# A change to a kernel

A Trainium2 kernel in raw Bass. Each change is traced through the code before it is run; then its result is given, and at the end why.

## The inputs

From the reference program:

~~~python
kernel_name = 'mk_seq_postln_d1_jaxref_r8_f17f9a'
_drawn_inputs = setup_inputs
def setup_inputs(seed: int=0):
    np.random.seed(seed)
    _w = jnp.asarray
    def _L0_attn_setup():
        import jax, jax.numpy as jnp
        import numpy as np
        H, KV, HD, HID = (32, 8, 128, 512)
        THETA, FACTOR, HI_FF, LO_FF, ORIG_MAX = (500000.0, 8.0, 4.0, 1.0, 1024)
        def _llama3_inv_freq():
            inv = 1.0 / THETA ** (np.arange(0, HD, 2, dtype=np.float64) / HD)
            wavelen = 2.0 * np.pi / inv
            low_wl = ORIG_MAX / LO_FF
            high_wl = ORIG_MAX / HI_FF
            smooth = (ORIG_MAX / wavelen - LO_FF) / (HI_FF - LO_FF)
            scaled = np.where(wavelen > low_wl, inv / FACTOR, inv)
            mid = (wavelen <= low_wl) & (wavelen >= high_wl)
            scaled = np.where(mid, (1 - smooth) * inv / FACTOR + smooth * inv, scaled)
            return scaled.astype(np.float32)
        def _rope_cos_sin(T):
            inv = _llama3_inv_freq()
            pos = np.arange(T, dtype=np.float32)
            freqs = pos[:, None] * inv[None, :]
            emb = np.concatenate([freqs, freqs], axis=-1)
            return (jnp.asarray(np.cos(emb)), jnp.asarray(np.sin(emb)))
        def _rotate_half(x):
            x1, x2 = jnp.split(x, 2, axis=-1)
            return jnp.concatenate([-x2, x1], axis=-1)
        key = jax.random.key(seed)
        ks = jax.random.split(key, 5)
        s = 1.0 / np.sqrt(HID)
        return {'x': jax.random.normal(ks[0], (1, 256, HID), jnp.float32), 'wq': jax.random.normal(ks[1], (HID, H * HD), jnp.float32) * s, 'wk': jax.random.normal(ks[2], (HID, KV * HD), jnp.float32) * s, 'wv': jax.random.normal(ks[3], (HID, KV * HD), jnp.float32) * s, 'wo': jax.random.normal(ks[4], (H * HD, HID), jnp.float32) * s}
    _L0_attn_in = _L0_attn_setup()
    def _L0_ffn_setup():
        import jax, jax.numpy as jnp
        import numpy as np
        RMS_EPS = 1e-05
        key = jax.random.key(seed)
        k1, k2, k3, k4 = jax.random.split(key, 4)
        B, S, H, I = (1, 256, 512, 1792)
        x = jax.random.normal(k1, (B, S, H), dtype=jnp.float32)
        ln_w = jnp.ones((H,), dtype=jnp.float32)
        gate_w = jax.random.normal(k2, (I, H), dtype=jnp.float32) * 0.02
        up_w = jax.random.normal(k3, (I, H), dtype=jnp.float32) * 0.02
        down_w = jax.random.normal(k4, (H, I), dtype=jnp.float32) * 0.02
        return {'x': x, 'ln_w': ln_w, 'gate_w': gate_w, 'up_w': up_w, 'down_w': down_w}
    _L0_ffn_in = _L0_ffn_setup()
    _d = {'L0_attn_x': _L0_attn_in['x'], 'L0_attn_wq': _L0_attn_in['wq'], 'L0_attn_wk': _L0_attn_in['wk'], 'L0_attn_wv': _L0_attn_in['wv'], 'L0_attn_wo': _L0_attn_in['wo'], 'L0_ffn_ln_w': _L0_ffn_in['ln_w'], 'L0_ffn_gate_w': _L0_ffn_in['gate_w'], 'L0_ffn_up_w': _L0_ffn_in['up_w'], 'L0_ffn_down_w': _L0_ffn_in['down_w']}
    _x0 = _d['L0_attn_x']
    _d['L0_attn_x'] = jax.random.normal(jax.random.fold_in(jax.random.key(seed), 1), (1, 1024, 512), dtype=_x0.dtype)
    del _x0
    return _d
def setup_inputs(seed=0):
    import zlib
    import numpy as np
    out = dict(_drawn_inputs(seed))
    spreads = {'L0_ffn_ln_w': (1.0, 0.2)}
    factors = {}
    for name, (base, spread) in spreads.items():
        noise = np.random.default_rng([zlib.crc32(name.encode()), seed]).standard_normal(out[name].shape)
        drawn = base * np.exp(spread * noise) if base else spread * noise
        out[name] = jnp.asarray(drawn.astype(out[name].dtype))
    for name, factor in factors.items():
        out[name] = (out[name] * factor).astype(out[name].dtype)
    return out
~~~

## The kernel

This version passes the check below. Parts that the changes do not touch are left out, as marked.

~~~python
from contextlib import ExitStack
import concourse.bass as bass
from concourse import mybir
F32 = mybir.dt.float32
F32R = mybir.dt.float32r
BF16 = mybir.dt.bfloat16
ALU = mybir.AluOpType
ACT = mybir.ActivationFunctionType
AX = mybir.AxisListType
P = 128
HEADS, KV_HEADS, HD = 32, 8, 128
T, HID, INTER = 1024, 512, 1792
REP = HEADS // KV_HEADS
NT = T // P
NC = HID // P
HALF = T // 2
HT = NT // 2
GROUPS = KV_HEADS
PAIRS = INTER // (2 * P)
LN_EPS = 1e-5
RMS_EPS = 1e-5
SCALAR_TILES = NT - 1
EARLY_TILES = 2
WARM_UP = 9
MASKED = 3.0e38
QB = P // 4
PITCH = (4, 7)
# ... lines 28 to 34 stand in the diff
        "head": REP, "pt0": REP * 2, "pt1": REP * 3,
        "x": REP * 4 + 6,
        "copy": REP * 2 + 4,
        "split": REP * 2 + 2,
        "y": REP * NT,
        "rope": REP * 2 + 2,
        "rot0": REP + 1, "rot1": REP + 1,
        "product": REP * 4 + 4,
        "recip": REP * 2,
        "pv0": REP, "pv1": REP,
        "wq": REP, "wo": REP, "wkv": 2,
        "stats": 0,
    }
    def __init__(self):
        self.n = dict.fromkeys(self.PER, 0)
        self.marks = {}
        self.group = 0
    def __getitem__(self, kind):
        return self.n[kind] + self.PER[kind] * self.group
    def at(self, kind, local):
        return local + self.PER[kind] * self.group
    def mark(self, name, kind):
        self.marks[name] = (kind, self.n[kind])
    def marked(self, name):
        return self.at(*self.marks[name])
    def add(self, kind, count=1):
        self.n[kind] += count
    def enter(self, group):
        self.group = group
    def leave(self, iterations):
        self.group = 0
        for kind, per in self.PER.items():
            self.n[kind] += per * (iterations - 1)
        for name, (kind, local) in self.marks.items():
            self.marks[name] = (kind, local + self.PER[kind] * (iterations - 1))
def products(kind, half):
# ... lines 71 to 105 stand in the diff
    width = P * (i + 1)
    if width <= 512:
        return [(0, 0, width)]
    return [(0, 0, width // 2), (512, width // 2, width // 2)]
def layer_kernel(nc, x, x_t, wq, wk, wv, wo, ln_w, gate_t, up_t, down_t, cos_t, sin_t, out):
    x_v = x.rearrange("b (i p) d -> p (b i) d", p=P)
    out_v = out.rearrange("b (i p) d -> p (b i) d", p=P)
    wq_v = wq.rearrange("(c p) n -> p c n", p=P)
    wk_v = wk.rearrange("(c p) n -> p c n", p=P)
    wv_v = wv.rearrange("(c p) n -> p c n", p=P)
    ln_w_v = ln_w.rearrange("(c p) -> p c", p=P)
    x_t_v = x_t.rearrange("(c p) t -> p c t", p=P)
    gate_v = gate_t.rearrange("(c p) i -> p c i", p=P)
    up_v = up_t.rearrange("(c p) i -> p c i", p=P)
    down_v = down_t.rearrange("(n p) k -> p n k", p=P)
    with ExitStack() as ctx:
        def sb(name, shape, dt=F32):
            return ctx.enter_context(nc.sbuf_tensor(name, [P] + shape, dt))
# ... lines 124 to 126 left out
        xT_hi, xT_lo = sb("xT_hi", [NC, T], F32R), sb("xT_lo", [NC, T], F32R)
# ... lines 128 to 132 left out
        V_hi, V_lo = sb("V_hi", [NT, HD], F32R), sb("V_lo", [NT, HD], F32R)
# ... lines 134 to 136 left out
        wq_raw, wq_hi, wq_lo = sb("wq_raw", [NC, HD]), sb("wq_hi", [NC, HD], F32R), sb("wq_lo", [NC, HD], F32R)
        wkvo_raw = sb("wkvo_raw", [NC, HD])
        wkv_hi, wkv_lo = sb("wkv_hi", [NC, HD], F32R), sb("wkv_lo", [NC, HD], F32R)
        wo_hi, wo_lo = sb("wo_hi", [2, HID], F32R), sb("wo_lo", [2, HID], F32R)
# ... lines 141 to 145 left out
        ln_w_sb = sb("ln_w_sb", [NC])
# ... lines 147 to 152 left out
        def flat(tensor):
            dims = "abc"[:len(tensor.shape) - 1]
            return tensor[:] if len(dims) == 1 else tensor[:].rearrange(f"p {' '.join(dims)} -> p ({' '.join(dims)})")
        def part(tensor, at, shape):
            size = shape[0] * shape[1]
            return flat(tensor)[:, at:at + size].rearrange("p (a b) -> p a b", b=shape[1])
        gT = [part(t, 0, (NC, 2 * P)) for t in (Q_hi, Q_lo)]
        uT = [part(t, T, (NC, 2 * P)) for t in (K_hi, K_lo)]
        dT = [part(t, 0, (2, HID)) for t in (K_hi, K_lo)]
        act = [part(t[0], 0, (2, T)) for t in (PT_hi, PT_lo)]
        gate_raw, up_raw = part(turned[0], 0, (NC, 2 * P)), part(cos_sb, 0, (NC, 2 * P))
        nx = [flat(turned[1])[:, k * HID:(k + 1) * HID] for k in range(NT - 1)] + [sin_sb[:, 0:HID]]
        down_raw = part(probs, 0, (2, HID))
        xT_raw = part(y, 0, (NC, T))
        start_c = part(turned[1], 0, (2, HALF))
        S = ctx.enter_context(nc.psum_tensor("S", [P, 2, T], F32))
        ACC = ctx.enter_context(nc.psum_tensor("ACC", [P, 4, HALF], F32))
        xbank = [[S[:, c // 2, (c % 2) * HALF:(c % 2 + 1) * HALF] for c in range(NC)],
                 [ACC[:, c] for c in range(NC)]]
        def of_tiles(tensor, tiles, key=None):
            half, first, count = tiles[0] // HT, tiles[0] % HT, len(tiles)
            units = tensor[half][:].rearrange("p a (n i) -> p a n i", i=QB)
            if key is not None:
                at = first * PITCH[half] + key
                return units[:, :, at:at + (count - 1) * PITCH[half] + 1:PITCH[half], :]
            rows, at = tiles[-1] + 1, first * PITCH[half]
            if count == 1:
                return units[:, :, at:at + rows, :].rearrange("p a r i -> p a (r i)")
            whole = units[:, :, at:at + count * PITCH[half], :].rearrange("p a (u r) i -> p a u (r i)", u=count)
# ... lines 182 to 188 left out
        wq_in, wkv_in, wo_in = sem("wq_in"), sem("wkv_in"), sem("wo_in")
# ... lines 190 to 203 left out
        x_done = sem("x_done")
        copy_done = sem("copy_done")
        split_hi_done = sem("split_hi_done")
        split_done = sem("split_done")
# ... lines 208 to 214 left out
        rope_lo_done = sem("rope_lo_done")
# ... lines 216 to 235 left out
        def _(sp):
            sp.dma_start(wq_raw[:], wq_v[:, :, 0:HD]).then_inc(wq_in, 16)
            for arrived, (half, begin, end) in zip(x_t_in, X_PARTS):
                if (half, begin) == (1, 0):
                    sp.dma_start(wkvo_raw[:], wk_v[:, :, 0:HD]).then_inc(wkv_in, 16)
# ... lines 241 to 245 left out
            sp.dma_start(wkvo_raw[:], wv_v[:, :, 0:HD]).then_inc(wkv_in, 16)
            def load_wq(h):
                sp.wait_ge(wq_done, h)
                sp.dma_start(wq_raw[:], wq_v[:, :, bass.ds(h * HD, HD)]).then_inc(wq_in, 16)
            def load_wo(h, before, count):
                sp.wait_ge(before, count)
                wo_rows = wo[bass.ds(h * HD, HD), :].rearrange("p (c n) -> p c n", c=NC)
                sp.dma_start(wkvo_raw[:], wo_rows).then_inc(wo_in, 16)
            n = Tally()
            def rotate():
                r, h = n.n["rope"] % 2, HD // 2
# ... lines 257 to 260 left out
                n.add("rope")
            def turn_over(k):
                half, tiles = SENT[k][0] // HT, SENT[k]
                cols = slice(tiles[0] % HT * PITCH[half] * QB, (tiles[-1] % HT * PITCH[half] + tiles[-1] + 1) * QB)
# ... lines 265 to 267 left out
            def step(j, i, last=False):
                n.add("tile")
                for k, tiles in enumerate(SENT):
                    if tiles[-1] == i:
                        sp.wait_ge(turn_done, n["tile"])
                        turn_over(k)
                for kind, half, _ in finished(j, i, last):
                    n.add("x")
                    if kind in "qk":
                        rotate()
                    n.add("copy", kind == "v")
            for u, (kind, _) in enumerate(START):
                n.add("x")
                if kind in "qk":
                    rotate()
                n.add("copy", kind == "v")
                if u == 0:
                    load_wq(1)
            load_wq(2)
            sp.wait_ge(xt_lo_done, 2 * NC)
            sp.dma_start(y[:], x_v).then_inc(x_in, 16)
# ... lines 289 to 294 stand in the diff
                        sp.dma_start(ln_w_sb[:], ln_w_v).then_inc(ln_w_in, 16)
            with sp.Fori(0, GROUPS - 1) as g:
                n.enter(g)
                for j, i in LOOP_STEPS:
                    if i == 1 and j in (1, 3):
                        sp.wait_ge(wo_done, g * REP + j)
                        w_v = wk_v if j == 1 else wv_v
                        sp.dma_start(wkvo_raw[:], w_v[:, :, bass.ds(g * HD + HD, HD)]).then_inc(wkv_in, 16)
                    if i == 0:
                        load_wq(g * REP + (j + 2))
                    if i == 5:
                        load_wo(g * REP + j, *((wkv_done, g * 2 + (3 + j // 2)) if j % 2 else (wo_done, g * REP + j)))
                    step(j, i)
            n.leave(GROUPS - 1)
            for j, i in LAST_STEPS:
                if i == 0 and j + 2 < REP:
                    load_wq((GROUPS - 1) * REP + j + 2)
                if i == 5:
                    load_wo((GROUPS - 1) * REP + j, wo_done, (GROUPS - 1) * REP + j)
                step(j, i, last=True)
                if (j, i) == (REP - 1, 5):
                    sp.wait_ge(pt_in[0], HEADS * 64)
                    sp.wait_ge(pt_in[1], HEADS * 64)
                    sp.dma_start(gate_raw, gate_v[:, :, 0:2 * P]).then_inc(gate_in, 16)
                    sp.wait_ge(rope_sum_done, n["rope"])
# ... lines 320 to 327 left out
            sp.wait_ge(turn_done, HEADS * NT)
# ... lines 329 to 341 left out
        def _(pool):
# ... lines 343 to 353 left out
            def split(kind, raw, hi, lo, arrived, done, both=False):
                if both:
                    pool.wait_ge(arrived, n[kind] * 16 + 16)
                    nc.gpsimd.tensor_tensor(hi, raw, zero[:, 0:1].to_broadcast([P, NC * HD]), ALU.add).then_inc(w_hi_done, 1)
                pool.wait_ge(w_hi_done, n["wq"] + n["wo"] + n["wkv"] + 1)
                nc.gpsimd.tensor_tensor(lo, raw, hi.bitcast(F32), ALU.subtract).then_inc(done, 1)
                n.add(kind)
            def split_wq(both=False):
                split("wq", flat(wq_raw), flat(wq_hi), flat(wq_lo), wq_in, wq_done, both)
            def split_wkv(first=False, both=False):
                hi, lo = (wo_hi[:, 1], wo_lo[:, 1]) if first else (flat(wkv_hi), flat(wkv_lo))
                split("wkv", flat(wkvo_raw), hi, lo, wkv_in, wkv_done, both)
            def split_wo():
                slot = n.n["wo"] % 2
                split("wo", flat(wkvo_raw), wo_hi[:, slot], wo_lo[:, slot], wo_in, wo_done)
            def rope_sum(half, ago):
                r, cols = (n.n["rope"] - 1 - ago) % 2, slice(half * HALF, (half + 1) * HALF)
# ... lines 371 to 373 left out
                nc.gpsimd.tensor_tensor(rope_s[:, r], rope_s[:, r], sin_sb[:, cols], ALU.mult).then_inc(product_done, 1)
                n.add("product", 2)
                pool.wait_ge(product_done, n["product"])
                nc.gpsimd.tensor_tensor(qk_raw[:, r], qk_raw[:, r], rope_s[:, r], ALU.add).then_inc(rope_sum_done, 1)
            def rope_low(hi, lo, ago=0):
                r = (n.n["rope"] - 1 - ago) % 2
                pool.wait_ge(rope_hi_done, n["rope"] - ago)
                nc.gpsimd.tensor_tensor(lo, qk_raw[:, r], hi.bitcast(F32), ALU.subtract).then_inc(rope_lo_done, 1)
            def k_half(a, slot, half):
                return a[:, bass.ds(slot, 1), half * HALF:(half + 1) * HALF].rearrange("p a b -> p (a b)")
            def qk_halves(kind, half, head, k_slot):
                if kind == "q":
                    return [a[:, half * HALF:(half + 1) * HALF] for a in (Q_hi, Q_lo)]
                return [k_half(a, k_slot, half) for a in (K_hi, K_lo)]
            def pt_low(k):
                pool.wait_ge(pt_hi_done[0], n["pt0"] + 1)
                lo, hi = of_tiles(PT_lo, SENT[k]), of_tiles(PT_hi, SENT[k])
# ... lines 391 to 396 stand in the diff
                    split_wkv()
                for _, half, _, later, _ in ropes_due("sum", j, i, last):
                    rope_sum(half, later)
                for kind, half, head, later, _ in ropes_due("low", j, i, last):
# ... lines 401 to 408 stand in the diff
            pool.wait_ge(wq_done, 1)
            n.add("wq")
            split_wkv(both=True)
            split_wkv(first=True, both=True)
            pool.wait_ge(x_done, 3)
            split_wq(both=True)
            pool.wait_ge(cos_in, 16)
            pool.wait_ge(sin_in, 16)
            pool.wait_ge(rope_lo_done, 4)
            n.add("copy", len(START))
            n.add("rope", 4)
            n.add("rot0", 2)
            n.add("rot1", 2)
            for j, i in FIRST_HEAD:
                step(j, i, 0)
            with pool.Fori(0, GROUPS - 1) as g:
                n.enter(g)
                k_slot = pool.snap((g + 1) % 2)
                for j, i in LOOP_STEPS:
                    step(j, i, k_slot)
            n.leave(GROUPS - 1)
            for j, i in LAST_STEPS:
# ... lines 431 to 454 left out
        def _(act_e):
# ... lines 456 to 469 left out
            def pt_high(k, head):
                act_e.wait_ge(pt_in[k], head * 64 + 64)
                nc.scalar.activation(of_tiles(PT_hi, SENT[k]), of_tiles(PT_lo, SENT[k]).bitcast(F32),
                                     ACT.Copy).then_inc(pt_hi_done[SENT[k][0] // HT], 1)
            def weight_hi(kind, hi, raw, arrived):
                act_e.wait_ge(arrived, n[kind] * 16 + 16)
                nc.scalar.activation(hi, raw, ACT.Copy).then_inc(w_hi_done, 1)
                n.add(kind)
            def rope_high(hi, ago=0, summed=qk_raw):
                act_e.wait_ge(rope_sum_done, n["rope"] - ago)
                nc.scalar.activation(hi, summed[:, (n.n["rope"] - 1 - ago) % 2], ACT.Copy).then_inc(rope_hi_done, 1)
            def copy_out(kind, half, start=False):
                act_e.wait_ge(x_done, n["x"] + 1)
                dst, src = qk_raw[:, n.n["rope"] % 2], ACC[:, n.n["x"] % 2 * 2]
                if kind == "v":
                    dst = V_stage[:, half * HALF:(half + 1) * HALF].rearrange("p (k i b) -> p k b i", k=HT, b=4)
                    src = src.rearrange("p (k b i) -> p k b i", k=HT, b=4)
                if kind in "qk" and n.n["rope"] >= 2:
                    act_e.wait_ge(rope_sum_done if start else rope_lo_done, n["rope"] - 1)
                nc.scalar.activation(dst, src, ACT.Copy,
                                     scale=-1.0 if kind == "q" else 1.0).then_inc(copy_done, 1)
                n.add("rope", kind in "qk")
                n.add("x")
            def split_high(kind, half):
                act_e.wait_ge(x_done, n["x"] + 1)
                bank = n.n["x"] % 2 * 2
                if kind == "pv":
                    dst, src = by_query(O_hi, half), by_block(bank)
                else:
                    dst, src = V_hi[:, half * HT:(half + 1) * HT, :].rearrange("p a b -> p (a b)"), ACC[:, bank]
                nc.scalar.activation(dst, src, ACT.Copy).then_inc(split_hi_done, 1)
                n.add("x")
# ... lines 502 to 520 stand in the diff
                    cols = slice(half * HALF, (half + 1) * HALF)
                    hi = Q_hi[:, cols] if kind == "q" else \
                        K_hi[:, bass.ds(k_slot, 1), cols].rearrange("p a b -> p (a b)")
                    rope_high(hi, later)
            def xT_high(half, count, banks, scale=False):
                for c in range(NC):
                    act_e.wait_ge(xt_done, count + c + 1)
                    nc.scalar.activation(xT_hi[:, c, half * HALF:(half + 1) * HALF], banks[c], ACT.Copy,
                                         scale=ln_w_sb[:, c:c + 1] if scale else 1.0).then_inc(xt_hi_done, 1)
            act_e.wait_ge(wq_in, 16)
            nc.scalar.activation(wq_hi[:], wq_raw[:], ACT.Copy).then_inc(w_hi_done, 1)
            for arrived, (half, begin, end) in zip(x_t_in, X_PARTS):
                act_e.wait_ge(arrived, 16)
                for c in range(begin, end):
                    cols = slice(half * HALF, (half + 1) * HALF)
                    nc.scalar.activation(xT_hi[:, c, cols], xT_raw[:, c, cols], ACT.Copy).then_inc(xt_hi_done, 1)
            def start_high(u, ago):
                kind, half = START[u]
                cols = slice(half * HALF, (half + 1) * HALF)
                rope_high(Q_hi[:, cols] if kind == "q" else K_hi[:, 0, cols], ago, start_c)
            for u, (kind, half) in enumerate(START):
# ... lines 542 to 548 left out
            for j, i in FIRST_HEAD:
                step(j, i, 0)
            with act_e.Fori(0, GROUPS - 1) as g:
                n.enter(g)
                k_slot = act_e.snap((g + 1) % 2)
                for j, i in LOOP_STEPS:
                    step(j, i, k_slot)
            n.leave(GROUPS - 1)
            for j, i in LAST_STEPS:
# ... lines 558 to 582 left out
                half, i2 = divmod(u, 2)
                act_e.wait_ge(prod_done, p * 4 + (u + 1))
                cols = slice(half * HALF, (half + 1) * HALF)
                nc.scalar.activation(act[0][:, i2, cols], rope_s[:, u % 2], ACT.Copy).then_inc(act_hi_done, 1)
            def pair(p, first=False, last=False):
                for u in range(4):
                    silu(p, u)
                    if first and u == 0:
                        xT_high(1, NC, xbank[1], scale=True)
                    act_high(p, u)
                    if u == 0:
                        if not first:
                            act_e.wait_ge(y_done, p * NT + y_base)
                        weight_high(p, 2)
                if not last:
                    weight_high(p + 1, 0)
                    weight_high(p + 1, 1)
# ... lines 600 to 607 stand in the diff
            weight_high(0, 0)
            weight_high(0, 1)
            act_e.wait_ge(ln_w_in, 16)
            xT_high(0, 0, xbank[0], scale=True)
            layer_deviation(1)
            rms_deviation(1)
            pair(0, first=True)
            with act_e.Fori(1, PAIRS - 1) as p:
                pair(p)
            pair(PAIRS - 1, last=True)
            def normalise(t):
                act_e.wait_ge(shift_done, t + 1)
                nc.scalar.activation(y[:, t, :], y[:, t, :], ACT.Identity, bias=shift[:, t:t + 1],
                                     scale=inv_spread[:, t:t + 1]).then_inc(out_ready, 1)
            for t in range(NT):
                act_e.wait_ge(var_done, NT + t + 1)
                deviation(slice(t, t + 1), mean_var[:, t, 1:2], eps_ln, 1.0)
# ... lines 625 to 627 left out
        def _(dve):
# ... lines 629 to 655 left out
            def start_low(k):
# ... lines 657 to 660 left out
                nc.vector.tensor_tensor(lo, start_c[:, k % 2], hi.bitcast(F32), ALU.subtract).then_inc(rope_lo_done, 1)
            def start_rope(k, meanwhile=None):
# ... lines 663 to 665 left out
                if k >= 2:
                    dve.wait_ge(rope_lo_done, k - 1)
# ... lines 668 to 676 left out
            def split_low(kind, half, head):
                dve.wait_ge(split_hi_done, n["split"] + 1)
                bank = n.n["x"] % 2 * 2
                if kind == "pv":
# ... lines 681 to 684 left out
                nc.vector.tensor_tensor(lo, src, hi.bitcast(F32), ALU.subtract).then_inc(split_done, 1)
                n.add("x")
                n.add("split")
                if kind == "pv":
                    reciprocals(head, half)
            def reciprocals(head, half):
                rows = slice(half * HT, (half + 1) * HT)
                nc.vector.reciprocal(row_rcp[:, head % 2, rows], row_sum[:, head % 2, rows]).then_inc(rcp_done, 1)
                n.add("recip")
            def add_rows(t, head):
                dve.wait_ge(y_done, n["y"] + 1)
                dve.wait_ge(rcp_done, n["recip"])
                nc.vector.scalar_tensor_tensor(out=y[:, t, :], in0=ACC[:, 1 + n.n["y"] % 2 * 2],
                                               scalar=row_rcp[:, head % 2, t:t + 1], in1=y[:, t, :],
                                               op0=ALU.mult, op1=ALU.add).then_inc(y_free, 1)
                n.add("y")
            def splits(j, i, last=False):
                for kind, half, head in finished(j, i, last) if j >= 0 else ():
                    if kind in ("pv", "vt"):
                        split_low(kind, half, head)
                    else:
                        n.add("x")
            def step(j, i, last=False):
                tile = n.n["tile"] - 1
# ... lines 709 to 719 stand in the diff
            for half in range(2):
                for c in range(NC):
                    dve.wait_ge(xt_hi_done, half * NC + c + 1)
                    cols = slice(half * HALF, (half + 1) * HALF)
                    nc.vector.tensor_tensor(xT_lo[:, c, cols], xT_raw[:, c, cols], xT_hi[:, c, cols].bitcast(F32),
                                            ALU.subtract).then_inc(xt_lo_done, 1)
            dve.wait_ge(const_done, 8)
            dve.wait_ge(cos_in, 16)
            dve.wait_ge(sin_in, 16)
            for k in range(3):
                start_rope(k)
            start_rope(3, meanwhile=lambda: maximum(0))
            start_low(3)
            dve.wait_ge(copy_done, len(START))
            nc.vector.memset(eps_rms[:], RMS_EPS).then_inc(y_free, ADDS_BEFORE)
            n.add("x", len(START))
            for j, i in FIRST_HEAD:
                step(j, i)
            dve.wait_ge(x_in, 16)
            with dve.Fori(0, GROUPS - 1) as g:
                n.enter(g)
                for j, i in LOOP_STEPS:
                    step(j, i)
            n.leave(GROUPS - 1)
            for j, i in LAST_STEPS:
# ... lines 745 to 768 left out
                    statistics(t, rows_done)
                for t in ts:
                    aggregate(t)
            def inverses(turn, cols):
                dve.wait_ge(std_done, turn)
                nc.vector.reciprocal(inv_spread[:, cols], spread[:, cols]).then_inc(inv_done, 1)
                dve.wait_ge(inv_done, turn)
            def layer_norm(t):
                return nc.vector.tensor_scalar(y[:, t, :], y[:, t, :], mean_var[:, t, 0:1], inv_spread[:, t:t + 1],
                                               ALU.subtract, ALU.mult)
            def rms_norm(t):
                nc.vector.tensor_scalar(nx[t], y[:, t, :], inv_spread[:, t:t + 1], None, ALU.mult).then_inc(nx_done, 1)
            def xT_low(half):
                for c in range(NC):
                    dve.wait_ge(xt_hi_done, (2 + half) * NC + c + 1)
                    cols = slice(half * HALF, (half + 1) * HALF)
                    nc.vector.scalar_tensor_tensor(out=xT_lo[:, c, cols], in0=xbank[half][c], scalar=ln_w_sb[:, c:c + 1],
                                                   in1=xT_hi[:, c, cols].bitcast(F32), op0=ALU.mult,
# ... lines 787 to 792 stand in the diff
                add_rows(t, REP - 1)
            variances(tiles[0], n["y"])
            for k in (2, 3, 4):
                pt_low(k)
            inverses(1, cols[0])
            for t in tiles[0]:
                if t == 2:
                    split_low("pv", 1, REP - 1)
                layer_norm(t).then_inc(ln_done, 1)
            for t in (4, 5):
                add_rows(t, REP - 1)
            inverses(2, cols[0])
            for t in tiles[0]:
                rms_norm(t)
            for t in (6, 7):
                add_rows(t, REP - 1)
            y_base = n["y"]
            xT_low(0)
            variances(tiles[1], y_base)
            inverses(3, cols[1])
            for t in tiles[1]:
                layer_norm(t).then_inc(ln_done, 1)
            inverses(4, cols[1])
            for t in tiles[1]:
# ... lines 817 to 845 left out
                if t > 0:
                    aggregate(t - 1)
                statistics(t, y_base + (PAIRS - 1) * NT + t + 1)
                if t >= EARLY_TILES:
                    for done in early if t == EARLY_TILES else [t - 1]:
                        inverse(done)
            aggregate(NT - 1)
            finish(NT - 2)
            inverse(NT - 1)
            finish(NT - 1)
        @block.tensor
        def _(pe):
            n = Tally()
            def product(dst, a, b, start, stop):
                nc.tensor.matmul(dst, a[0], b[0], start=start, stop=False)
                nc.tensor.matmul(dst, a[0], b[1], start=False, stop=False)
                return nc.tensor.matmul(dst, a[1], b[0], start=False, stop=stop)
# ... lines 863 to 869 stand in the diff
                for col, key, width in score_chunks(i):
                    dst = S[:, slot, col:col + width]
                    k = [a[:, bass.ds(k_slot, 1), key:key + width].rearrange("p a b -> p (a b)") for a in (K_hi, K_lo)]
                    nc.tensor.matmul(dst, q[0], k[0], start=True, stop=False)
                    nc.tensor.matmul(dst, q[0], k[1], start=False, stop=False)
                    last = nc.tensor.matmul(dst, q[1], k[0], start=False, stop=True)
                last.then_inc(score_done, 1)
                n.add("tile")
            def other(kind, half, head, begin, end, start=False):
                bank = n.n["x"] % 2 * 2
                acc, count = ACC[:, bank], products(kind, half)
                if begin == 0 and ("bank", bank) in n.marks:
                    pe.wait_ge(copy_done if n.marks["bank", bank][0] == "copy" else split_done, n.marked(("bank", bank)))
                if begin == 0 and kind in "qkv":
                    if kind == "q":
                        pe.wait_ge(wq_done, n["wq"] + 1)
                    else:
                        pe.wait_ge(wkv_done, n["wkv"] + 1)
                for k in range(begin, end):
                    if start and kind == "q":
                        pe.wait_ge(xt_lo_done, half * NC + k + 1)
                    if kind in "qkv":
                        w = (wq_hi, wq_lo) if kind == "q" else (wkv_hi, wkv_lo)
                        if start and kind == "v":
                            w = [a[:, 1].rearrange("p (c n) -> p c n", n=HD) for a in (wo_hi, wo_lo)]
                        cols = slice(half * HALF, (half + 1) * HALF)
                        last = product(acc, [a[:, k, :] for a in w], [a[:, k, cols] for a in (xT_hi, xT_lo)],
                                       k == 0, k == count - 1)
                    if kind == "vt":
                        key = (half * HT + k) * P
# ... lines 900 to 905 stand in the diff
                        last = product(acc.rearrange("p (a u i) -> p a u i", a=4, i=QB)[:, :, first:, :],
                                       [v[:, k, :] for v in (V_hi, V_lo)], pts, k == 0, k == count - 1)
                if end < count:
                    return
                last.then_inc(x_done, 1)
                n.add("x")
# ... lines 912 to 923 stand in the diff
                if t % HT == 0:
                    pe.wait_ge(split_done, n.marked(("pv", t // HT)))
                pe.wait_ge(wo_done, n["wo"] + 1)
                pe.wait_ge(y_free, n["y"] + (ADDS_BEFORE - 1))
                cols, slot = slice(t * P, (t + 1) * P), n.n["wo"] % 2
                o, w = (O_hi[:, cols], O_lo[:, cols]), (wo_hi[:, slot], wo_lo[:, slot])
                product(ACC[:, 1 + n.n["y"] % 2 * 2], o, w, True, True).then_inc(y_done, 1)
                n.add("y")
                n.add("wo", t == NT - 1)
            def step(j, i, slots, last=False):
                if not (last and (j, i) == LAST_STEPS[-1]):
                    following = j + (i + 1) // NT
# ... lines 936 to 942 stand in the diff
                    pe.wait_ge(nx_done, t + 1)
                    for c in range(NC):
                        last = nc.tensor.transpose(xbank[half][c][:, t % HT * P:(t % HT + 1) * P],
                                                   nx[t][:, c * P:(c + 1) * P], ident[:])
                        if t % HT == HT - 1:
                            last.then_inc(xt_done, 1)
            pe.wait_ge(const_done, 5)
            for _ in range(WARM_UP):
                nc.tensor.matmul(ACC[:, 1, 0:P], ident[:], ident[:], start=True, stop=True).then_inc(warm_done, 1)
            pe.wait_ge(warm_done, WARM_UP)
# ... lines 953 to 959 stand in the diff
            with pe.Fori(0, GROUPS - 1) as g:
                n.enter(g)
                slots = (pe.snap(g % 2), pe.snap((g + 1) % 2))
                for j, i in LOOP_STEPS:
                    step(j, i, slots)
            n.leave(GROUPS - 1)
            for j, i in LAST_STEPS:
                step(j, i, ((GROUPS - 1) % 2, 0), last=True)
            def gate_up(p, u, first=False):
                half, i2 = divmod(u, 2)
                if u >= 2 or not first:
                    pe.wait_ge(prod_done, p * 4 + (u - 1))
                cols, rows = slice(half * HALF, (half + 1) * HALF), slice(i2 * P, (i2 + 1) * P)
                for bank, w in enumerate((gT, uT)):
                    if u == 0:
                        pe.wait_ge(fw_lo_done, p * 3 + (1 + bank))
                    for c in range(NC):
                        if first and (u, bank, c) == (1, 1, NC // 2):
                            pe.wait_ge(y_free, y_base + ADDS_BEFORE)
                            transpose_rows(1)
                        if first and u % 2 == 0 and bank == 0:
                            pe.wait_ge(xt_lo_done, (2 + half) * NC + c + 1)
                        last = product(S[:, u % 2, bank * HALF:(bank + 1) * HALF], [a[:, c, rows] for a in w],
                                       [a[:, c, cols] for a in (xT_hi, xT_lo)], c == 0, c == NC - 1)
                last.then_inc(gu_done, 1)
            def down(p, t):
                if t % HT == 0:
                    pe.wait_ge(act_lo_done, p * 4 + (2 + t // HT * 2))
                pe.wait_ge(y_free, p * NT + (y_base + t + (ADDS_BEFORE - HT + 1)))
                cols = slice(t * P, (t + 1) * P)
                for i2 in range(2):
                    last = product(ACC[:, t % HT], [a[:, i2, cols] for a in act], [a[:, i2, :] for a in dT],
                                   i2 == 0, i2 == 1)
                last.then_inc(y_done, 1)
            def pair(p):
                for u in range(4):
                    gate_up(p, u)
                downs(p)
            def downs(p, tiles=range(NT)):
                if 0 in tiles:
# ... lines 1000 to 1006 stand in the diff
                rows(t)
            y_base = n["y"]
            transpose_rows(0)
            gate_up(0, 0, first=True)
            gate_up(0, 1, first=True)
            gate_up(0, 2, first=True)
            gate_up(0, 3, first=True)
            downs(0)
            with pe.Fori(1, PAIRS - 1) as p:
                pair(p)
            for u in range(3):
                gate_up(PAIRS - 1, u)
            downs(PAIRS - 1, range(EARLY_TILES))
            gate_up(PAIRS - 1, 3)
            downs(PAIRS - 1, range(EARLY_TILES, NT))
def rope_tables():
    import numpy as np
# ... lines 1024 to 1054 left out
        args.append(nc.dram_tensor(name, a.shape, mybir.dt.from_np(a.dtype), kind="ExternalInput").ap())
# ... lines 1056 to 1059 left out
~~~

## The check

Each version is built for the chip and then run in the instruction-level simulator with its race detector on. The run must end, and the outputs must be finite and agree with the reference within bounds. A version can fail by a data race, a semaphore race, a deadlock, NaN or inf, wrong values, a read of memory that it has not written, or a refusal by the build. The simulator fills memory that was never written with NaN and refuses most reads of bytes that still belong to an earlier tile. The race detector takes semaphore waits and drains, with what follows from them, as order. Queue order serves between TensorE's matmuls and transposes, except in the row-tile case below; on another engine it does not order a compute instruction's write after an earlier compute instruction's read, whatever the distance. It also counts as data races, when nothing orders them, two engines on one PSUM bank and 32-partition quadrant, reads included; two matmuls from different row tiles of one tiling mode into one bank and quadrant; and two Pool instructions in which different Q7 cores both read or both write the same 16 partitions, the cores being counted from each operand's start partition. A wait on an engine's compute instruction covers its earlier compute instructions. Most reads of SBUF or PSUM bytes last written under another tensor's name are refused, padding included.

## Change 1, to the kernel above

~~~diff
--- before.py
+++ after.py
@@ -28,7 +28,7 @@
 UNITS = (16, 29)
 SENT = ((0, 1), (2, 3), (4, 5), (6,), (7,))
 ADDS_BEFORE = 2
-KV_AT = {(2, 2): ("k", 0), (3, 2): ("k", 1), (3, 6): ("v", 0), (4, 2): ("v", 1)}
+KV_AT = {(1, 6): ("k", 0), (2, 6): ("k", 1), (3, 6): ("v", 0), (4, 6): ("v", 1)}
 class Tally:
     PER = {
         "tile": REP * NT,
@@ -71,35 +71,44 @@
     return {"pv": HT * (half + 1), "vt": HT}.get(kind, NC)
 def extras(j, i, last=False):
     heads = REP if last else 2 * REP
-    if i == 0 and j + 1 < heads:
-        return [("q", 0, j + 1, 0, NC)]
-    if i == 5:
-        return [("q", 1, j + 1, 0, NC)] * (j + 1 < heads) + [("vt", h, j, 0, HT) for h in range(2)] * (j % REP == 0)
+    units = []
+    if i in (0, 2) and j + 1 < heads:
+        units += [("q", i // 2, j + 1, 0, NC)]
+    if i == 3 and j > 0:
+        units += [("pv", 1, j - 1, 0, HT)]
+    if i == 4 and j > 0:
+        units += [("pv", 1, j - 1, HT, NT)]
+    if i == 7:
+        units += [("pv", 0, j, 0, HT)]
     if (j, i) in KV_AT and not last:
-        return [KV_AT[j, i] + (REP, 0, NC)]
-    if i == 3 and j > 0:
-        return [("pv", 1, j - 1, 0, HT)]
-    if i == 4:
-        return [("pv", 1, j - 1, HT, NT)] * (j > 0)
-    if i == 7:
-        return [("pv", 0, j, 0, HT)]
-    return []
+        units += [KV_AT[j, i] + (REP, 0, NC)]
+    if (j % REP, i) in ((0, 6), (1, 1)):
+        units += [("vt", j % REP, j, 0, HT)]
+    return units
 def row_tiles(j, i):
-    return {1: [0, 1], 2: [2, 3], 6: [4, 5], 7: [6, 7]}.get(i, []) if j > 0 else []
+    ago, tiles = ROWS_AT.get(i, (1, []))
+    return [(t, j - ago) for t in tiles if j >= ago]
 def finished(j, i, last=False):
     return [(kind, half, head) for kind, half, head, _, end in extras(j, i, last) if end == products(kind, half)]
 HIGH_AT = ((3, 0), (5, 0), (7, 0), (0, 1), (1, 1))
 LOW_AT = {0: (2,), 1: (3,), 2: (4,)}
-ROPE_STEPS = {"sum": 2, "high": 3, "low": 4}
+ROWS_AT = {0: (2, [6, 7]), 1: (1, [0, 1]), 4: (1, [2]), 5: (1, [3]), 7: (1, [4, 5])}
+LATER = {("q", 0): (2, 3, 4), ("q", 1): (3, 5, 6), ("k", 0): (2, 3, 4), ("k", 1): (2, 3, 4)}
+STAGES = ("sum", "high", "low")
 def ropes_due(stage, j, i, last=False):
     def projected(ago):
         jj, ii = divmod(j * NT + i - ago, NT)
         return [unit for unit in (finished(jj, ii, last) if jj >= 0 else []) if unit[0] in "qk"]
-    before = sum(len(projected(later)) for later in range(1, ROPE_STEPS[stage]))
-    return [unit + (before, before + len(projected(0))) for unit in projected(ROPE_STEPS[stage])]
-FIRST_HEAD = [(0, i) for i in range(NT)]
-LOOP_STEPS = [(j, i) for j in range(1, REP + 1) for i in range(NT)]
-LAST_STEPS = [(j, i) for j in range(1, REP) for i in range(NT)]
+    due = []
+    for ago in range(NT, 0, -1):
+        before = sum(len(projected(later)) for later in range(1, ago))
+        due += [unit + (before, before + len(projected(0))) for unit in projected(ago)
+                if LATER[unit[:2]][STAGES.index(stage)] == ago]
+    return due
+ALL_STEPS = [(j, i) for j in range(REP + 2) for i in range(NT)]
+FIRST_HEAD = ALL_STEPS[:NT + 1]
+LOOP_STEPS = ALL_STEPS[NT + 1:(REP + 1) * NT + 1]
+LAST_STEPS = ALL_STEPS[NT + 1:REP * NT]
 X_PARTS = [(0, 0, 1), (0, 1, 2), (0, 2, NC), (1, 0, 2), (1, 2, NC)]
 START = [("q", 0), ("k", 0), ("q", 1), ("k", 1), ("v", 0), ("v", 1)]
 def score_chunks(i):
@@ -289,6 +298,8 @@
             for j, i in FIRST_HEAD:
                 if i == 5:
                     load_wo(0, wkv_done, 2)
+                if (j, i) == (1, 0):
+                    load_wq(3)
                 step(j, i)
                 if i == 1:
                     with nc.allow_non_contiguous_dma(reason="512 words, once"):
@@ -391,6 +402,8 @@
                 nc.gpsimd.tensor_tensor(lo, lo.bitcast(F32), hi.bitcast(F32), ALU.subtract).then_inc(pt_lo_done[0], 1)
                 n.add("pt0")
             def step(j, i, k_slot, last=False):
+                if i == 7:
+                    split_wo()
                 if i in (4, 5):
                     pt_low(i - 4)
                 if i == 4 and not last and j in (1, 3):
@@ -401,8 +414,6 @@
                     rope_low(*qk_halves(kind, half, head, k_slot), later)
                 if i == 6 and not (last and j >= REP - 2):
                     split_wq()
-                if i == 7:
-                    split_wo()
                 for kind, half, head in finished(j, i, last):
                     n.add("rope", kind in "qk")
                     n.add("copy", kind in "qkv")
@@ -502,19 +513,19 @@
             def step(j, i, k_slot, last=False):
                 if not (last and (j, i) == LAST_STEPS[-1]):
                     exponent(j + (i + 1) // NT, (i + 1) % NT)
+                if i == 7:
+                    weight_hi("wo", wo_hi[:, n.n["wo"] % 2], flat(wkvo_raw), wo_in)
+                for k, (step_of, ago) in enumerate(HIGH_AT):
+                    if i == step_of and j >= ago:
+                        pt_high(k, n["head"] - ago)
                 for kind, half, head in finished(j, i, last):
                     if kind in "qkv":
                         copy_out(kind, half)
                     else:
                         split_high(kind, half)
-                for k, (step_of, ago) in enumerate(HIGH_AT):
-                    if i == step_of and j >= ago:
-                        pt_high(k, n["head"] - ago)
                 if i == 3 and not last and j in (1, 3):
                     weight_hi("wkv", flat(wkv_hi), flat(wkvo_raw), wkv_in)
-                if i == 7:
-                    weight_hi("wo", wo_hi[:, n.n["wo"] % 2], flat(wkvo_raw), wo_in)
-                if i == 5 and not (last and j >= REP - 2):
+                if i == 3 and not (last and j >= REP - 2):
                     weight_hi("wq", flat(wq_hi), flat(wq_raw), wq_in)
                 n.add("head", i == NT - 1)
                 for kind, half, head, _, later in ropes_due("high", j, i, last):
@@ -600,8 +611,8 @@
             y_base = HEADS * NT
             act_e.wait_ge(eps_done, 1)
             nc.scalar.activation(table_scratch[:], eps_ln[:], ACT.Sqrt)
-            pt_high(3, HEADS - 1)
-            pt_high(4, HEADS - 1)
+            for k in (3, 4):
+                pt_high(k, HEADS - 1)
             layer_deviation(0)
             split_high("pv", 1)
             rms_deviation(0)
@@ -709,11 +720,11 @@
                 if not (last and (j, i) == LAST_STEPS[-1]):
                     maximum((i + 1) % NT)
                 turn(i, tile)
+                splits(*((j, i - 1) if i else (j - 1, NT - 1)), last)
                 for k in LOW_AT.get(i, ()) if j > 0 else ():
                     pt_low(k)
-                splits(*((j, i - 1) if i else (j - 1, NT - 1)), last)
-                for t in row_tiles(j, i):
-                    add_rows(t, j - 1)
+                for t, head in row_tiles(j, i):
+                    add_rows(t, head)
             nc.vector.memset(eps_ln[:], LN_EPS).then_inc(eps_done, 1)
             dve.wait_ge(w_hi_done, 1)
             nc.vector.tensor_tensor(wq_lo[:], wq_raw[:], wq_hi[:].bitcast(F32), ALU.subtract).then_inc(wq_done, 1)
@@ -787,6 +798,8 @@
                                                    op1=ALU.subtract).then_inc(xt_lo_done, 1)
             tiles = [range(HT), range(HT, NT)]
             cols = [slice(0, HT), slice(HT, NT)]
+            for t in (6, 7):
+                add_rows(t, REP - 2)
             splits(*LAST_STEPS[-1], last=True)
             dve.wait_ge(ln_w_in, 16)
             for t in tiles[0]:
@@ -863,7 +876,7 @@
             def scores(j, i, k_slot):
                 slot = n.n["tile"] % 2
                 if i % HT == 0:
-                    pe.wait_ge(rope_lo_done, n.marked(("q", i // HT)))
+                    pe.wait_ge(rope_lo_done, n.marked(("q", i // HT, j % 2)))
                 if n.n["tile"] >= 2:
                     pe.wait_ge(exp_done, n["tile"] - 1)
                 q = [a[:, i * P:(i + 1) * P] for a in (Q_hi, Q_lo)]
@@ -900,6 +913,8 @@
                         last = nc.tensor.transpose(acc[:, k * P:(k + 1) * P], V_stage[:, key:key + P], ident[:])
                     if kind == "pv":
                         first = max(0, k - HT * half)
+                        if k == 0 and head % REP == 0:
+                            pe.wait_ge(split_done, n.marked(("vt", half)))
                         if k == 0:
                             pe.wait_ge(pt_lo_done[half], (n[f"pv{half}"] + 1) * (2 + half))
                         pts = [of_tiles(pt, range(half * HT + first, half * HT + HT), k) for pt in (PT_hi, PT_lo)]
@@ -912,12 +927,13 @@
                 released = "copy" if kind in "qkv" else "split"
                 n.add(released)
                 n.mark(("bank", bank), released)
+                if released == "split":
+                    n.mark((kind, half), released)
                 if kind == "pv":
-                    n.mark((kind, half), released)
                     n.add(f"pv{half}")
                 if kind in "qk":
                     n.add("rope")
-                    n.mark((kind, half), "rope")
+                    n.mark((kind, half, head % 2), "rope")
                 if half == 1 and kind in "qkv":
                     n.add("wq" if kind == "q" else "wkv")
             def rows(t):
@@ -936,7 +952,7 @@
                     scores(following, (i + 1) % NT, slots[following // REP])
                 for part in extras(j, i, last):
                     other(*part)
-                for t in row_tiles(j, i):
+                for t, _ in row_tiles(j, i):
                     rows(t)
             def transpose_rows(half):
                 for t in range(half * HT, (half + 1) * HT):
@@ -953,7 +969,7 @@
             for u, (kind, half) in enumerate(START):
                 other(kind, half, 0, 0, NC, start=True)
                 if kind == "k":
-                    n.mark(("q", half), "rope")
+                    n.mark(("q", half, 0), "rope")
             scores(0, 0, 0)
             for j, i in FIRST_HEAD:
                 step(j, i, (0, 0))
@@ -1000,7 +1016,7 @@
                     pe.wait_ge(fw_lo_done, p * 3 + 3)
                 for t in tiles:
                     down(p, t)
-            for t in range(HT):
+            for t in (6, 7, 0, 1, 2, 3):
                 rows(t)
             other("pv", 1, REP - 1, 0, NT)
             for t in range(HT, NT):
~~~

### Trace

1. Hunks in order.
- `KV_AT`: k0, k1, v1 move to (1,6), (2,6), (4,6); v0 stays at (3,6).
- `extras`: q half 1 moves from i=5 to i=2; vt half 0 to (0,6)/(4,6), vt half 1 to (1,1).
- `ROWS_AT`: output rows spread, with 6,7 at i=0 two heads late. `LATER`: per-kind rope delays.
- Steps: first part ends at (1,0); loop is (1,1)..(5,0); last is (1,1)..(3,7).
- SP: `load_wq(3)` at (1,0).
- Pool: `split_wo` first in step 7.
- ACT: wo and `pt_high` before copies, wq high part at i=3.
- DVE: `splits` before `pt_low`, rows carry a head; tail adds 6,7 of REP-2.
- PE: q marks keyed by head parity, vt marks, new vt wait before pv, tail rows 6,7 first.

2. Do the `Tally.PER` totals still hold? `ALL_STEPS[9:41]` is 32 steps. Units per trip: q 8, k/v 4, pv 8, vt 2, so x=22, even, and the bank parity repeats. rope=10, copy=12, split=10, rows: (1,1) through (5,0) gives 32 = REP*NT. Each equals its PER entry. At loop entry bank 0 was last used by q0 of (1,0), x=10, and bank 2 by pv0 of (0,7), x=9; at a trip's end these are q0 of (5,0) and pv0 of (4,7), the same kinds. Counts are copy 9 then 21, split 2 then 12. They agree.

3. Do the q marks name the right projection? After the first part rope is 7: START 4, q0h1=5, q1h1=6, q0h2=7. Scores (0,4) in step (0,3) come after q1h1, but use `("q", 1, 0)`, set to 4 by START's k1. Scores (1,4) use `("q",1,1)`=6. In the loop: q1h2=8, k0=9, q0h3=10, q1h3=11, k1=12, q0h4=13, q1h4=14, q0h5=15, q1h5=16, q0h6=17. That is 6+10 and 7+10 at the end. Scores (4,0), in step (3,7), wait for 13, which covers both new K halves. The parity key closes the overwrite.

4. Rope pipeline order. q0 sum/high/low at 2/3/4; q1 at 5/7/next 0; k of step 6 at next 0/1/2. Sum order q0, q1, k, q0; high 3, 7, next 1, next 3; low 4, next 0, next 2, next 4. All keep the projection order. For q1's low at next 0 with a k between, `before`=1, so Pool uses slot (rope-2)%2, which is q1's; ACT's high in step 7 has k already counted, also 1.

5. Can a raw slot be reused early or deadlock? q1 at (2,2) reuses the slot of k0 from (1,6). `copy_out` waits `rope_lo_done` for k0, whose low is Pool step (2,2); that needs ACT's high from (2,1) and q0's sum before it, needing SP's rotate at (2,0). None needs ACT's (2,2) copy. q0 at (2,0) reuses q1's slot of (1,2): Pool (2,0) first sums k0, rotated at SP (1,6), then does q1's low using ACT (1,7). No cycle. The DMA wait lines inside `rotate` and the top of `rope_sum` are left out.

6. Q overwritten under scores? q1's high in ACT step (j,7) follows `exponent(j+1,0)`, which consumes scores issued after PE tile (j,7). q0's high at step 3 follows the exponent of tile 3 in step 2, hence after that tile. Lows follow the high through `rope_hi_done`. Closed.

7. wq. ACT writes `wq_hi` at (j,3), after its step 2 copy waited on x_done for q1. SP loads: 1, 2, then 3 at (1,0), then g*4+4..7 at (2,0)..(5,0); last g=6 reaches 31. `LAST_STEPS` has no j=1, i=0, so none repeats. Head 31 is split at the last part's (1,6). The high order on ACT is wkv, wq, wo; Pool splits at 4, 6, 7, the same order.
Could ACT's earlier first increment of `w_hi_done` in (0,3) satisfy a startup wait of Pool? It waits for `wq_in` 48, whose DMA waits for `wq_done` 2, set after Pool's last `both` split. Ordered, so no semaphore race.

8. wkv and wo. K weights written at (1,3), after v1 of the previous (4,6); V weights at (3,3), after k1's copy at (2,6). SP's raw load at (1,1) waits for wo of step 7. The wo slot of head j is rewritten in ACT (j,7); its former user, head j-2, finishes rows 6,7 in PE (j,0), before the scores that ACT has awaited. Pool's low follows that high.

9. V path. vt has no wait for V_stage. vt0 at (4,6) is preceded by v1, whose bank wait is on q1's copy at (4,2), later than v0's copy at (3,6). vt1 at (5,1) follows pv0 of (4,7), whose bank wait is v1's own copy. At the start, vt0 is x=8 and awaits the copy of x=6, after both START v copies.
V halves overwritten while pv reads? vt0's split follows pv1 of head 3, ended at (4,4); vt1's too. pv0 of head 4 reads only half 0 and waits for `("vt", 0)`; pv1 of head 4 at the next trip's (1,3) waits for `("vt", 1)`, marked at (1,1) of that trip. Closed by the added wait.

10. Does that wait deadlock at (0,7)? PE has issued scores (1,0) first, so DVE can run `maximum(0)`, turn, then vt0's low part; ACT's high was in (0,6). pv0 then proceeds, and DVE adds rows afterwards. The count moves on.

11. Rows. O half 0: rows 0..3 at 1, 1, 4, 5, overwritten by pv0 splitting at 7, which awaits a later matmul of PE. O half 1: rows 4,5 at (j,7), 6,7 at (j+1,0), overwritten after (j+1,4). PE rows 6 needs add 4 from DVE (j,7); rows 0 at (j+1,1) needs add 6 from DVE (j+1,0). Both precede. Reciprocals of head h survive until h+2's half 1, at DVE (h+3,5); the late add is at (h+2,0). `n["wo"]` advances only at t=7, so 6,7 use the old slot. Banks 1/3 stay apart from 0/2.

12. PT moves and tail. `pt_high` at 3, 5, 7 overwrites halves whose pv ended at (j-1,7) or (j,4), already awaited by ACT's `split_high`. DVE k=2 at (1,0) and 11 more through (5,0) make 12 per trip. Tail: PE rows 6,7,0..3 match DVE adds 6,7 (REP-2), splits pv0, then 0..3 (REP-1); pv1 then 4..7. y totals HEADS*NT. Lines of `turn_over` are left out; at i=5 the last finished unit is still pv1 at (j,4).

13. Weighing: no fault is found. The riskiest new access is pv reading freshly transposed V under the split vt schedule, closed by `pe.wait_ge(split_done, n.marked(("vt", half)))`; next is the late q1 rope, closed by the parity marks. Remaining risk lies in left-out wait lines. The forecast is a pass.

Verdict before the run: it passes the check (chance of passing: 84 in 100).

### Result

The version passed the check.

## Why change 1 passed

A near version failed with a data race:

~~~text
RaceCondition: Single-core race (core 0)
READ(V_hi) without proper synchronization with prior op WRITE(V_hi) which is Activation instruction #34, but this READ is only synchronized with Activation instructions through #32.
Prior Instruction I-1084 : ACT Activation wait:S[x_done]>=9 out=[dt.float32r@V_hi_set:[[1024, 128], [1, 512]]] in=[dt.float32@ACC_set:[[2048, 128], [1, 512]], 0, 1, 0] func=ActivationFunctionType.Copy  update:S[split_hi_done]++1
[cut]
~~~

From that version to this one:

~~~diff
--- before.py
+++ after.py
@@ -75,7 +75,7 @@
     if i in (0, 2) and j + 1 < heads:
         units += [("q", i // 2, j + 1, 0, NC)]
+    if i == 3 and j > 0:
+        units += [("pv", 1, j - 1, 0, HT)]
     if i == 4 and j > 0:
-        units += [("pv", 1, j - 1, 0, HT)]
-    if i == 5 and j > 0:
         units += [("pv", 1, j - 1, HT, NT)]
     if i == 7:
@@ -91,7 +91,7 @@
 def finished(j, i, last=False):
     return [(kind, half, head) for kind, half, head, _, end in extras(j, i, last) if end == products(kind, half)]
-HIGH_AT = ((3, 0), (5, 0), (0, 1), (1, 1), (2, 1))
-LOW_AT = {1: (2,), 2: (3,), 3: (4,)}
-ROWS_AT = {0: (2, [6, 7]), 1: (1, [0, 1]), 3: (1, [2, 3]), 7: (1, [4, 5])}
+HIGH_AT = ((3, 0), (5, 0), (7, 0), (0, 1), (1, 1))
+LOW_AT = {0: (2,), 1: (3,), 2: (4,)}
+ROWS_AT = {0: (2, [6, 7]), 1: (1, [0, 1]), 4: (1, [2]), 5: (1, [3]), 7: (1, [4, 5])}
 LATER = {("q", 0): (2, 3, 4), ("q", 1): (3, 5, 6), ("k", 0): (2, 3, 4), ("k", 1): (2, 3, 4)}
 STAGES = ("sum", "high", "low")
@@ -299,4 +299,6 @@
                 if i == 5:
                     load_wo(0, wkv_done, 2)
+                if (j, i) == (1, 0):
+                    load_wq(3)
                 step(j, i)
                 if i == 1:
@@ -610,5 +612,5 @@
             act_e.wait_ge(eps_done, 1)
             nc.scalar.activation(table_scratch[:], eps_ln[:], ACT.Sqrt)
-            for k in (2, 3, 4):
+            for k in (3, 4):
                 pt_high(k, HEADS - 1)
             layer_deviation(0)
@@ -912,4 +914,6 @@
                     if kind == "pv":
                         first = max(0, k - HT * half)
+                        if k == 0 and head % REP == 0:
+                            pe.wait_ge(split_done, n.marked(("vt", half)))
                         if k == 0:
                             pe.wait_ge(pt_lo_done[half], (n[f"pv{half}"] + 1) * (2 + half))
@@ -924,6 +928,7 @@
                 n.add(released)
                 n.mark(("bank", bank), released)
+                if released == "split":
+                    n.mark((kind, half), released)
                 if kind == "pv":
-                    n.mark((kind, half), released)
                     n.add(f"pv{half}")
                 if kind in "qk":
~~~

The easiest place to break is the first read of a freshly transposed V. `(j % REP, i) in ((0, 6), (1, 1))` puts only vt half 0 before pv half 0 of head 0.

Counting `x` from `START`'s six units: q 6 and 7, vt 8 (bank 0), pv 9 (bank 2, the other of the pair). So pv's bank wait names the copy of unit 7, not the split of unit 8. In the passing kernel both vt units ran at i=5, so pv half 0 took the same bank as vt half 0, and its bank wait on `split_done` covered that split.

The near version lacked `pe.wait_ge(split_done, n.marked(("vt", half)))`. Its message prints the Activation write of `V_hi` with `x_done`>=9, which is unit 8, while the read was synchronized only through Activation #32, short of #34. The reader is not printed; it is likely the pv matmul at (0,7).

Here the mark under `if released == "split":` records vt's count, 1 for this unit. DVE raises `split_done` after waiting for `split_hi_done`, so one wait covers both `V_hi` and `V_lo`. The rule, from the check, is that semaphore waits give order between engines. It passed with this wait.

The trace in hindsight. The forecast was right. Step 9 decided it, with step 10 showing that the added wait cannot deadlock; step 13 named the same line. Step 12 has one false count: "11 more through (5,0) make 12 per trip". The steps (1,1) through (5,0) hold 2+3+3+3+1 = 12 `pt_low` calls on DVE, and (1,0) lies before the loop, so it is 12 more and 13 with (1,0). The 12 per trip still matches `"pt1": REP * 3`. Steps 5 and 12 left the DMA waits in `rotate` and the left-out lines of `turn_over` open, and step 7's `wq_in` 48 rests partly on left-out start-up counts. The pass settles these doubts for the simulator; a chip run is not run.

To carry over. When units that share alternating PSUM banks are rescheduled, recount which unit each bank wait now names, and check that every reader of the data still waits for its writer.
